# A change to a kernel

A Trainium2 kernel in raw Bass. Each change is traced through the code before it is run; then its result is given, and at the end why.

## The inputs

The reference program's inputs, by name, type and shape:

~~~text
x: float32 [10000, 512]
src: int32 [2500]
dst: int32 [2500]
L0_gnn_W: float32 [512, 512]
L0_gnn_b: float32 [512]
L0_mix_W_in: float32 [512, 512]
L0_mix_b_in: float32 [512]
L0_mix_Wq: float32 [64, 32]
L0_mix_Wk: float32 [64, 32]
L0_mix_Wv: float32 [64, 64]
L0_mix_W_out: float32 [512, 512]
L0_mix_b_out: float32 [512]
L0_ffn_Wg: float32 [512, 8]
L0_ffn_W1: float32 [8, 512, 32]
L0_ffn_b1: float32 [8, 32]
L0_ffn_W2: float32 [8, 32, 512]
L0_ffn_b2: float32 [8, 512]
L0_ffn_ln_g: float32 [512]
L0_ffn_ln_b: float32 [512]
L0_ffn_out_g: float32 [512]
L0_ffn_out_b: float32 [512]
~~~

## The kernel

This version passes the check below. Parts that the changes do not touch are left out, as marked.

~~~python
from contextlib import ExitStack
import concourse.bass as bass
from concourse import mybir
ALU = mybir.AluOpType
ACT = mybir.ActivationFunctionType
AX = mybir.AxisListType
F32 = mybir.dt.float32
F16 = mybir.dt.float16
I32 = mybir.dt.int32
U32 = mybir.dt.uint32
ROP = bass.bass_isa.ReduceOp
P = 128
N, D = 10000, 512
EDGES = 2500
HEADS, HEAD, SLICE = 8, 64, 32
QC = HEADS * SLICE
EXPERTS, HID = 8, 32
HC = EXPERTS * HID
ZC = HC + EXPERTS
KD = D // P
PAIRS = HEADS // 2
TILES = -(-N // P)
# ... lines 23 to 26 left out
ACT_SCALE = 1024.0
W_TOP = 2.0 ** 14
EXP_MASK = 0x7F800000
SPARE = P
# ... lines 31 to 59 left out
class Mem:
    def __init__(self, nc, stack, lasting):
        self.nc, self.stack, self.lasting, self.own = nc, stack, lasting, []
    def sb(self, name, shape, dt=F32):
        return self.stack.enter_context(self.nc.sbuf_tensor(name, shape, dt))
    def ps(self, name, shape, dt=F32):
        return self.stack.enter_context(self.nc.psum_tensor(name, shape, dt))
    def sem(self, name):
        handle = self.lasting.enter_context(self.nc.semaphore(name))
        self.own.append(handle)
        return handle
    def clear_sems(self):
        for handle in self.own:
            self.nc.gpsimd.sem_clear(handle)
        self.nc.all_engine_barrier()
    def sems(self, name, n):
        return [self.sem(f"{name}{i}") for i in range(n)]
class Arena(Mem):
    def __init__(self, nc, stack, lasting, tensor):
        super().__init__(nc, stack, lasting)
        self.flat, self.at = tensor[:].rearrange("p a b -> p (a b)"), 0
    def sb(self, name, shape, dt=F32):
        count = 1
        for n in shape[1:]:
            count *= n
        words = -(-count * (2 if dt == F16 else 4) // 4)
        view = self.flat[0:shape[0], self.at:self.at + words]
        self.at += words
        if dt != F32:
            view = view.bitcast(dt)
        if len(shape) == 3:
            view = view.rearrange("p (a b) -> p a b", a=shape[1])
        if len(shape) == 4:
            view = view.rearrange("p (a b c) -> p a b c", a=shape[1], b=shape[2])
        return view
class Chain:
    def __init__(self, eng, sem):
        self.eng, self.sem, self.n = eng, sem, 0
    def do(self, ins):
        self.n += 1
        return ins.then_inc(self.sem, 1)
    def settle(self):
        self.eng.wait_ge(self.sem, self.n)
def split(own, nc, jobs):
    for hi, lo, value, scale in jobs:
        own.do(nc.vector.tensor_scalar(hi, value, scale, None, ALU.mult))
    own.settle()
    for hi, lo, value, scale in jobs:
        own.do(nc.vector.scalar_tensor_tensor(lo, value, scale, hi, ALU.mult, ALU.subtract))
def power_of_two(nc, out, value):
    return nc.vector.tensor_scalar(out.bitcast(I32), value.bitcast(I32), EXP_MASK, None, ALU.bitwise_and)
# ... lines 111 to 113 left out
        win = m.sb("p_win", [P, KD, D])
# ... lines 115 to 118 left out
        bcol = m.sb("p_bcol", [P, PAIRS])
# ... lines 120 to 122 left out
        peak = m.sb("p_peak", [P, 2])
        peakb = m.sb("p_peakb", [P, 1])
        peak_all = m.sb("p_peak_all", [P, 2])
        pow2 = m.sb("p_pow2", [P, 2])
# ... lines 127 to 132 left out
        earlier = m.sb("p_earlier", [P, P])
# ... lines 134 to 144 left out
        ps_t = m.ps("pp_t", [P, 2, D])
        ps_w = m.ps("pp_w", [P, 2, D])
# ... lines 147 to 149 left out
        (win_in, wg_in, bd_in, bcol_in, edges_in, dstrow_in, dinv_out, spare_out) = (
            m.sem("p_" + n) for n in ("win_in", "wg_in", "bd_in", "bcol_in", "edges_in", "dstrow_in",
                                      "dinv_out", "spare_out"))
# ... lines 153 to 335 left out
def first_pass(nc, keep, x, h_table, y_table):
    with ExitStack() as st:
        m = Mem(nc, st, keep.lasting)
        X, R = 4, 2
# ... lines 340 to 366 left out
        with nc.Block() as block:
# ... lines 368 to 488 left out
            def _(act):
# ... lines 490 to 500 left out
                def high_q(t):
                    act.wait_ge(q_ps, t.n + 1)
                    nc.scalar.activation(keep.qT_hi[:, t.n, :], ps_q[:, t.slot(R), 0:QC], ACT.Copy,
                                         scale=ACT_SCALE).then_inc(qT_hi_ok, 1)
                def h_rows(t):
# ... lines 506 to 510 left out
                    nc.scalar.activation(hb[:, b, :], ps_h[:, b, :], ACT.Identity,
                                         scale=keep.hcoef[:, bass.ds(t.n, 1)]).then_inc(h_ok, 1)
                over_tiles(act, X, [(0, h_rows), (-3, high_q), (1, high_half), (-1, exponent)])
            @block.tensor
            def _(pe):
                def parts(b):
                    return ((xT_hi, keep.w_hi), (xT_lo, keep.w_hi), (xT_hi, keep.w_lo))
                def h_product(t):
# ... lines 519 to 522 left out
                    for k in range(KD):
                        for n, (xs, ws) in enumerate(parts(b)):
                            last = nc.tensor.matmul(ps_h[:, b, :], xs[:, b, k * P:(k + 1) * P], ws[:, k, D:2 * D],
                                                    start=(k == 0 and n == 0), stop=(k == KD - 1 and n == 2))
                    last.then_inc(h_ps, 1)
                def transposes(t):
# ... lines 529 to 532 left out
                    for k in range(KD):
                        last = nc.tensor.transpose(ps_x[:, b, k * P:(k + 1) * P], xn[:, b, k * P:(k + 1) * P],
                                                   keep.ident[:])
                    last.then_inc(xT_ps, 1)
                def qk_product(t):
# ... lines 538 to 541 left out
                    for k in range(KD):
                        for n, (xs, ws) in enumerate(parts(b)):
                            last = nc.tensor.matmul(ps_qk[:, b, :], xs[:, b, k * P:(k + 1) * P], ws[:, k, 0:D],
                                                    start=(k == 0 and n == 0), stop=(k == KD - 1 and n == 2))
                    last.then_inc(qk_ps, 1)
                def q_transposes(t):
# ... lines 548 to 553 left out
                    for c in range(2):
                        last = nc.tensor.transpose(ps_q[:, b, c * P:(c + 1) * P], qb[:, t.slot(X), c * P:(c + 1) * P],
                                                   keep.ident[:])
                    last.then_inc(q_ps, 1)
# ... lines 558 to 564 stand in the diff
        kmax_all = m.sb("b_kmax_all", [P, QC])
        xb = m.sb("b_x", [P, X, D])
        xs_hi = m.sb("b_x_hi", [P, X, D], F16)
        xs_lo = m.sb("b_x_lo", [P, R, D], F16)
        xn = m.sb("b_xn", [P, X, D])
        shift = m.sb("b_shift", [P, TILES])
        ones = m.sb("b_ones", [P, 1], F16)
        kb = m.sb("b_k", [P, X, QC])
# ... lines 573 to 576 left out
        same = m.sb("b_same", [P, P])
        hsrc = m.sb("b_hsrc", [P, D])
        msg = m.sb("b_msg", [P, D])
        dst_dinv = m.sb("b_dst_dinv", [P, 1])
        index = m.sb("b_index", [P, 3], I32)
        ps_g = m.ps("bp_g", [P, 2, D])
        ps_e = m.ps("bp_e", [P, D])
# ... lines 584 to 594 stand in the diff
            return t.uses(X)
        with nc.Block() as block:
            @block.sync
            def _(sp):
                def load(t):
                    if t.base >= X:
                        sp.wait_ge(xn_ok, t.n + 1 - X)
                    r = t.rows()
                    sp.dma_start(xb[0:r, t.slot(X), :], x[bass.ds(t.n * P, r), :]).then_inc(x_in[t.slot(X)], 16)
                def load_targets(t):
                    if not has_edges(t):
                        return
                    j = etile(t)
                    if t.base >= X:
                        sp.wait_ge(same_ok, j)
                    cols = ETAIL if t.j is None and t.base // X == ETILES - 1 else P
# ... lines 611 to 616 stand in the diff
                nc.gpsimd.partition_all_reduce(kmax_all[:], keep.kmax[:], P, ROP.max).then_inc(kmax_ready, 1)
                def gather(t):
                    if not has_edges(t):
                        return
                    j = etile(t)
                    if t.base >= X:
                        pool.wait_ge(sum_ps, j)
                        pool.wait_ge(msg_ok, j)
                    for n, table in enumerate((keep.src, keep.dst)):
                        nc.gpsimd.tensor_copy(index[:, n:n + 1], table[:, bass.ds(j, 1)]).then_inc(index_ok, 1)
                    pool.wait_ge(index_ok, j * 2 + 2)
                    stand_alone(pool)
                    pool.indirect_dma_start(hsrc[:], None, h_table, bass.IndirectOffsetOnAxis(
                        index[:, 0:1], 0)).then_inc(hsrc_in, 16)
                    stand_alone(pool)
                    pool.indirect_dma_start(dst_dinv[:], None, dinv_table, bass.IndirectOffsetOnAxis(
                        index[:, 1:2], 0)).then_inc(dinv_in, 16)
                def scatter(t):
# ... lines 635 to 637 left out
                    pool.wait_ge(msg_ok, j + 1)
                    if t.base >= X:
                        pool.wait_ge(added, 16 * j)
                    nc.gpsimd.tensor_copy(index[:, 2:3], keep.target[:, bass.ds(j, 1)]).then_inc(target_ok, 1)
                    pool.wait_ge(target_ok, j + 1)
                    stand_alone(pool)
# ... lines 644 to 649 stand in the diff
                nc.vector.memset(ln_act[:], 8.317766166719343).then_inc(ln_ok, 1)
                nc.vector.scalar_tensor_tensor(shift[:], keep.mean[:], -1.0, keep.rstd[:], ALU.mult, ALU.mult
                                               ).then_inc(shift_ok, 1)
                dve.wait_ge(kmax_ready, 1)
                def less_max(t):
                    if t.base >= X:
                        dve.wait_ge(k_lo_ok, t.n + 1 - X)
                    r = t.rows()
                    nc.vector.tensor_tensor(kb[0:r, t.slot(X), :], keep.k[0:r, t.n, :], kmax_all[0:r], ALU.subtract
                                            ).then_inc(less_ok, 1)
# ... lines 660 to 665 left out
                def high_k(t):
                    b = t.slot(R)
                    dve.wait_ge(exp_ok, t.n + 1)
                    if t.base >= R:
                        dve.wait_ge(g_ps, t.n + 1 - R)
# ... lines 671 to 678 left out
                def same_target(t):
# ... lines 680 to 683 left out
                    if t.base >= X:
                        dve.wait_ge(sum_ps, j)
                    nc.vector.tensor_scalar(same[:], dstrow[:], keep.dstf[:, bass.ds(j, 1)],
                                            None, ALU.is_equal).then_inc(same_ok, 1)
                over_tiles(dve, X, [(0, high_k), (0, low_x), (0, low_k), (2, less_max), (1, same_target)])
                dve.wait_ge(g_ps, TILES)
                nc.vector.tensor_scalar(keep.rk[:], ps_s[:, :, 0], ACT_SCALE, None, ALU.mult).then_inc(rk_ok, 1)
# ... lines 691 to 700 stand in the diff
                act.wait_ge(shift_ok, 1)
                def norm(t):
                    q, r = t.slot(X), t.rows()
                    act.wait_ge(x_in[q], 16 * (t.uses(X) + 1))
                    if t.base >= X:
                        act.wait_ge(x_lo_ok, t.n + 1 - X)
                    nc.scalar.activation(xn[0:r, q, :], xb[0:r, q, :], ACT.Identity,
                                         bias=shift[0:r, bass.ds(t.n, 1)], scale=keep.rstd[0:r, bass.ds(t.n, 1)]
                                         ).then_inc(xn_ok, 1)
                def exponent(t):
                    b = t.slot(X)
                    act.wait_ge(less_ok, t.n + 1)
                    r = t.rows()
                    nc.scalar.activation(kb[0:r, b, :], kb[0:r, b, :], ACT.Exp, bias=ln_act[0:r]).then_inc(exp_ok, 1)
                def high_x(t):
                    q = t.slot(X)
                    act.wait_ge(xn_ok, t.n + 1)
                    if t.base >= X:
                        act.wait_ge(g_ps, t.n + 1 - X)
                    r = t.rows()
                    nc.scalar.activation(xs_hi[0:r, q, :], xn[0:r, q, :], ACT.Copy).then_inc(x_hi_ok, 1)
                def message(t):
                    if not has_edges(t):
                        return
                    j = etile(t)
                    act.wait_ge(sum_ps, j + 1)
                    act.wait_ge(dinv_in, 16 * (j + 1))
                    if t.base >= X:
# ... lines 729 to 734 stand in the diff
                    b, r = t.slot(R), t.rows()
                    pe.wait_ge(x_lo_ok, t.n + 1)
                    pe.wait_ge(k_lo_ok, t.n + 1)
                    hi, lo = xs_hi[0:r, t.slot(X), :], xs_lo[0:r, b, :]
                    for c in range(2):
                        cols = slice(c * P, (c + 1) * P)
                        for n, (ks, xs) in enumerate(((k_hi, hi), (k_hi, lo), (k_lo, hi))):
                            last = nc.tensor.matmul(ps_g[:, c, :], ks[0:r, b, cols], xs,
                                                    start=(t.j is None and t.base == 0 and n == 0),
                                                    stop=(t.j is None and t.base == TILES - 1 and n == 2))
                        for n, ks in enumerate((k_hi, k_lo)):
                            last = nc.tensor.matmul(ps_s[:, c, 0:1], ks[0:r, b, cols], ones[0:r],
                                                    start=(t.j is None and t.base == 0 and n == 0),
                                                    stop=(t.j is None and t.base == TILES - 1 and n == 1))
                    last.then_inc(g_ps, 1)
                def sum_edges(t):
# ... lines 751 to 753 left out
                    pe.wait_ge(same_ok, j + 1)
                    pe.wait_ge(hsrc_in, 16 * (j + 1))
                    if t.base >= X:
                        pe.wait_ge(msg_ok, j)
# ... lines 758 to 783 stand in the diff
        peak_all = m.sb("f_peak_all", [P, 5])
        bound = m.sb("f_bound", [P, 4])
        pow2 = m.sb("f_pow2", [P, 4])
# ... lines 787 to 899 stand in the diff
                    for j in (2 * c, 2 * c + 1):
                        last = nc.tensor.matmul(ps_m[:, c, :], u[:, j, :], wvo[:, j, :], start=(j % 2 == 0),
                                                stop=(j % 2 == 1))
                last.then_inc(sem["m_ps"], 1)
# ... lines 904 to 926 stand in the diff
                dve.wait_ge(sem["z_ps"], 1)
                dve.wait_ge(sem["b1_in"], 16)
                own.do(nc.vector.tensor_tensor(f.zbias[:], ps_z[:, 0:ZC], f.zbias[:], ALU.add))
# ... lines 930 to 935 stand in the diff
                    for h in range(2):
                        rows = slice(h * HEAD, (h + 1) * HEAD)
# ... lines 938 to 1005 stand in the diff
        xT_hi = m.sb("c_xT_hi", [P, R, D], F16)
        xT_lo = m.sb("c_xT_lo", [P, R, D], F16)
        zb = m.sb("c_z", [P, R, ZC])
        hb = m.sb("c_h", [P, R, HC])
        hT_hi = m.sb("c_hT_hi", [P, R, HC], F16)
        hT_lo = m.sb("c_hT_lo", [P, R, HC], F16)
        conf3 = m.sb("c_conf3", [P, R, 3, EXPERTS], F16)
# ... lines 1013 to 1032 left out
        ps_z = m.ps("cp_z", [P, D])
# ... lines 1034 to 1043 left out
        sem = {n: m.sem("c_" + n) for n in names}
        with nc.Block() as block:
# ... lines 1046 to 1062 left out
            def _(pe):
                def attention(t):
# ... lines 1065 to 1067 left out
                    for c in range(2):
                        for n, (qs, ms) in enumerate(((keep.qT_hi, f.m_hi), (keep.qT_lo, f.m_hi),
                                                      (keep.qT_hi, f.m_lo))):
                            last = nc.tensor.matmul(ps_a[:, b, :], qs[:, t.n, c * P:(c + 1) * P], ms[:, c, :],
                                                    start=(c == 0 and n == 0), stop=(c == 1 and n == 2))
                    last.then_inc(sem["a_ps"], 1)
                def x2_transposes(t):
# ... lines 1075 to 1077 left out
                    for k in range(KD):
                        last = nc.tensor.transpose(ps_x[:, k * P:(k + 1) * P],
# ... lines 1080 to 1090 left out
                    last.then_inc(sem["z_ps"], 1)
# ... lines 1092 to 1137 left out
                    dve.wait_ge(sem["z_ps"], t.n + 1)
# ... lines 1139 to 1246 left out
                        act.wait_ge(sem["z_ps"], t.n + 1 - R)
# ... lines 1248 to 1282 left out
            def _(pool):
# ... lines 1284 to 1339 left out
                def offset(t):
# ... lines 1341 to 1347 left out
def program(nc, x, src, dst, gnn_W, gnn_b, W_in, b_in, Wq, Wk, Wv, W_out, b_out, Wg, W1, b1, W2, b2, ln_g, ln_b,
            out_g, out_b, out):
    h_table = nc.dram_tensor("h_table", [N, D], F32).ap()
    y_table = nc.dram_tensor("y_table", [N + SPARE, D], F32).ap()
    dinv_table = nc.dram_tensor("dinv_table", [TILES * P, 1], F32).ap()
    keep, f = Namespace(), Namespace()
    with ExitStack() as st:
        keep.lasting = st.enter_context(ExitStack())
        m = Mem(nc, st, keep.lasting)
        keep.ident = m.sb("ident", [P, P])
        keep.mhalf = m.sb("mhalf", [P, 1])
        keep.one = m.sb("one", [P, 1])
        keep.src = m.sb("src_t", [P, ETILES], I32)
        keep.dst = m.sb("dst_t", [P, ETILES], I32)
        keep.dstf = m.sb("dst_f", [P, ETILES])
        keep.target = m.sb("target", [P, ETILES], I32)
        keep.mean = m.sb("mean", [P, TILES])
        keep.rstd = m.sb("rstd", [P, TILES])
        keep.dinv = m.sb("dinv", [P, TILES])
        keep.hcoef = m.sb("hcoef", [P, TILES])
        keep.unscale = m.sb("unscale", [P, 2])
        keep.kmax = m.sb("kmax", [P, QC])
        keep.rk = m.sb("rk", [P, 2])
# ... lines 1371 to 1391 stand in the diff
        f.mhalf2 = m.sb("mhalf2", [P, 2])
# ... lines 1393 to 1405 stand in the diff
        "L0_ffn_b2", "L0_ffn_ln_g", "L0_ffn_ln_b", "L0_ffn_out_g", "L0_ffn_out_b"]
def kernel(**inputs):
    import numpy as np
    import concourse.bacc as bacc
# ... lines 1410 to 1421 left out
~~~

## The check

Each version is built for the chip and then run in the instruction-level simulator with its race detector on. The run must end, and the outputs must be finite and agree with the reference within bounds. A version can fail by a data race, a semaphore race, a deadlock, NaN or inf, wrong values, a read of memory that it has not written, or a refusal by the build. The simulator fills memory that was never written with NaN and refuses most reads of bytes that still belong to an earlier tile.

## Change 1, to the kernel above

~~~diff
--- before.py
+++ after.py
@@ -558,7 +558,7 @@
                 nc.tensor.matmul(ps_q[:, 0, :], keep.ones_b[:], keep.bias16[:], start=True, stop=True
                                  ).then_inc(bias_ps, 1)
                 over_tiles(pe, X, [(0, h_product), (-3, q_transposes), (1, transposes), (0, qk_product)])
-def second_pass(nc, keep, x, dst, h_table, y_table, dinv_table):
+def second_pass(nc, keep, f, x, dst, h_table, y_table, dinv_table, weights):
     with ExitStack() as st:
         m = Mem(nc, st, keep.lasting)
         X, R = 4, 2
@@ -584,11 +584,13 @@
         ps_s = m.ps("bp_s", [P, 2, D])
         x_in = m.sems("b_x_in", X)
         (kmax_in, dstrow_in, kmax_ready, ln_ok, xn_ok, less_ok, exp_ok, x_hi_ok, x_lo_ok, k_hi_ok, k_lo_ok, g_ps,
-         shift_ok, ones_ok, same_ok, hsrc_in, dinv_in, sum_ps, msg_ok, added, g_ok, rk_ok, index_ok, target_ok) = (
+         shift_ok, ones_ok, same_ok, hsrc_in, dinv_in, sum_ps, msg_ok, added, g_ok, rk_ok, index_ok, target_ok,
+         filled, g_ready) = (
             m.sem("b_" + n) for n in (
                 "kmax_in", "dstrow_in", "kmax_ready", "ln_ok", "xn_ok", "less_ok", "exp_ok", "x_hi_ok", "x_lo_ok",
                 "k_hi_ok", "k_lo_ok", "g_ps", "shift_ok", "ones_ok", "same_ok", "hsrc_in", "dinv_in", "sum_ps", "msg_ok",
-                "added", "g_ok", "rk_ok", "index_ok", "target_ok"))
+                "added", "g_ok", "rk_ok", "index_ok", "target_ok", "filled",
+                "g_ready"))
         def has_edges(t):
             return t.base % X == 0
         def etile(t):
@@ -611,6 +613,8 @@
                     sp.dma_start(dstrow[:, 0:cols], dst.rearrange("(a e) -> a e", a=1)[:, bass.ds(j * P, cols)]
                                  .to_broadcast([P, cols])).then_inc(dstrow_in, 16)
                 over_tiles(sp, X, [(2, load_targets), (5, load)])
+                sp.wait_ge(less_ok, f.over_tiles)
+                load_fold_inputs(sp, f, *weights)
             @block.gpsimd
             def _(pool):
                 nc.gpsimd.memset(ones[:], 1.0).then_inc(ones_ok, 1)
@@ -644,6 +648,12 @@
                     pool.indirect_dma_start(y_table, bass.IndirectOffsetOnAxis(index[:, 2:3], 0), msg[:], None,
                                             compute_op=ALU.add).then_inc(added, 16)
                 over_tiles(pool, X, [(2, gather), (-2, scatter)])
+                pool.wait_ge(less_ok, f.over_tiles)
+                for h in range(2):
+                    nc.gpsimd.memset(f.wv[h * HEAD:(h + 1) * HEAD, 1 - h, :], 0.0).then_inc(filled, 1)
+                    pool.wait_ge(filled, h + 1)
+                nc.gpsimd.memset(f.zbias[:, HC:ZC], 0.0).then_inc(filled, 1)
+                pool.wait_ge(filled, 3)
                 pool.wait_ge(added, 16 * ETILES)
             @block.vector
             def _(dve):
@@ -691,10 +701,9 @@
                 dve.wait_ge(rk_ok, 1)
                 nc.vector.reciprocal(keep.rk[:], keep.rk[:]).then_inc(rk_ok, 1)
                 dve.wait_ge(rk_ok, 2)
-                for c in range(2):
-                    nc.vector.tensor_scalar(keep.g[:, c, :], ps_g[:, c, :], keep.rk[:, c:c + 1], None, ALU.mult
-                                            ).then_inc(g_ok, 1)
-                dve.wait_ge(g_ok, 2)
+                nc.vector.tensor_scalar(keep.g[:, 0, :], ps_g[:, 0, :], keep.rk[:, 0:1], None, ALU.mult
+                                        ).then_inc(g_ok, 1)
+                dve.wait_ge(g_ok, 1)
             @block.scalar
             def _(act):
                 act.wait_ge(ln_ok, 1)
@@ -729,6 +738,11 @@
                         act.wait_ge(added, 16 * j)
                     nc.scalar.activation(msg[:], ps_e[:], ACT.Identity, scale=dst_dinv[:]).then_inc(msg_ok, 1)
                 over_tiles(act, X, [(2, norm), (1, high_x), (1, exponent), (-1, message)])
+                act.wait_ge(rk_ok, 2)
+                act.wait_ge(g_ps, TILES)
+                nc.scalar.activation(keep.g[:, 1, :], ps_g[:, 1, :], ACT.Copy, scale=keep.rk[:, 1:2]
+                                     ).then_inc(g_ready, 1)
+                act.wait_ge(g_ready, 1)
             @block.tensor
             def _(pe):
                 def products(t):
@@ -758,26 +772,69 @@
                     nc.tensor.matmul(ps_e[:], same[:], hsrc[:], start=True, stop=True).then_inc(sum_ps, 1)
                 pe.wait_ge(ones_ok, 1)
                 over_tiles(pe, X, [(-1, products), (0, sum_edges)])
-def fold(nc, keep, f, W_in, b_in, Wv, W_out, b_out, gnn_b, Wg, W1, b1, W2, b2, ln_g, ln_b, out_g, out_b):
+def fold_buffers(nc, keep, f, lasting):
     with ExitStack() as st:
-        m = Mem(nc, st, st)
-        win = m.sb("f_win", [P, KD, D])
-        wout = m.sb("f_wout", [P, PAIRS, D])
-        wv = m.sb("f_wv", [P, 2, HEAD])
+        m = Arena(nc, st, lasting, keep.k)
+        f.zbias = m.sb("zbias", [P, ZC])
+        f.gain = m.sb("gain", [P, D])
+        f.offset = m.sb("offset", [P, D])
+        f.b2s = m.sb("b2s", [3 * EXPERTS, D], F16)
+        f.m_hi = m.sb("m_hi", [P, 2, D], F16)
+        f.m_lo = m.sb("m_lo", [P, 2, D], F16)
+        f.w1_hi = m.sb("w1_hi", [P, KD, ZC], F16)
+        f.w1_lo = m.sb("w1_lo", [P, KD, ZC], F16)
+        f.w2_hi = m.sb("w2_hi", [P, 2, D], F16)
+        f.w2_lo = m.sb("w2_lo", [P, 2, D], F16)
+        f.kept = m.at
+        f.win = m.sb("f_win", [P, KD, D])
+        f.wout = m.sb("f_wout", [P, PAIRS, D])
+        f.wv = m.sb("f_wv", [P, 2, HEAD])
+        f.bcol = m.sb("f_bcol", [P, PAIRS])
+        f.row = m.sb("f_row", [SLICE, 2, D])
+        f.w1 = m.sb("f_w1", [P, KD, ZC])
+        f.w2 = m.sb("f_w2", [P, 2, D])
+        f.gcol = m.sb("f_gcol", [P, KD])
+        f.lbcol = m.sb("f_lbcol", [P, KD])
+        f.b2t = m.sb("f_b2t", [EXPERTS, D])
+        f.over_tiles = -(-m.at // QC)
+        f.loaded = m.at
+        f.sem = {n: m.sem("f_" + n) for n in ("win_in", "wout_in", "wv_in", "col_in", "row_in", "w1_in", "w2_in",
+                                              "b2_in", "b1_in", "out_in")}
+def load_fold_inputs(sp, f, W_in, b_in, Wv, W_out, b_out, gnn_b, Wg, W1, b1, W2, b2, ln_g, ln_b, out_g, out_b):
+    sem = f.sem
+    for v, tile in ((ln_b, f.lbcol), (ln_g, f.gcol), (b_in, f.bcol)):
+        sp.dma_start(tile[:], v.rearrange("(k p) -> p k", p=P), allow_slow_non_contiguous=True
+                     ).then_inc(sem["col_in"], 16)
+    for k in range(KD):
+        sp.dma_start(f.w1[:, k, 0:HC].rearrange("p (e j) -> p e j", e=EXPERTS),
+                     W1[:, k * P:(k + 1) * P, :].rearrange("e p j -> p e j")).then_inc(sem["w1_in"], 16)
+    sp.dma_start(f.w1[:, :, HC:ZC], Wg.rearrange("(k p) e -> p k e", p=P)).then_inc(sem["w1_in"], 16)
+    sp.dma_start(f.win[:], W_in.rearrange("(k p) n -> p k n", p=P)).then_inc(sem["win_in"], 16)
+    for h in range(2):
+        sp.dma_start(f.wv[h * HEAD:(h + 1) * HEAD, h, :], Wv).then_inc(sem["wv_in"], 16)
+    sp.dma_start(f.wout[:], W_out.rearrange("(j p) n -> p j n", p=P)).then_inc(sem["wout_in"], 16)
+    sp.dma_start(f.w2[:], W2.rearrange("e j n -> (e j) n").rearrange("(c p) n -> p c n", p=P)
+                 ).then_inc(sem["w2_in"], 16)
+    sp.dma_start(f.b2t[:], b2).then_inc(sem["b2_in"], 16)
+    sp.dma_start(f.zbias[:, 0:HC], b1.rearrange("e j -> (e j)").rearrange("(a n) -> a n", a=1)
+                 .to_broadcast([P, HC])).then_inc(sem["b1_in"], 16)
+    for n, v in enumerate((gnn_b, b_out)):
+        sp.dma_start(f.row[:, n, :], v.rearrange("(a n) -> a n", a=1).to_broadcast([SLICE, D])
+                     ).then_inc(sem["row_in"], 16)
+    for v, tile in ((out_g, f.gain), (out_b, f.offset)):
+        sp.dma_start(tile[:], v.rearrange("(a n) -> a n", a=1).to_broadcast([P, D])
+                     ).then_inc(sem["out_in"], 16)
+def fold(nc, keep, f):
+    with ExitStack() as st:
+        m = Arena(nc, st, keep.lasting, keep.k)
+        m.at = f.loaded
         wvT = m.sb("f_wvT", [P, P])
         wvo = m.sb("f_wvo", [P, PAIRS, D])
-        bcol = m.sb("f_bcol", [P, PAIRS])
         gT = m.sb("f_gT", [P, KD, QC])
         u = m.sb("f_u", [P, PAIRS, P])
         mm = m.sb("f_m", [P, 2, D])
-        row = m.sb("f_row", [SLICE, 2, D])
-        w1 = m.sb("f_w1", [P, KD, ZC])
         w1g = m.sb("f_w1g", [P, KD, ZC])
-        w2 = m.sb("f_w2", [P, 2, D])
-        gcol = m.sb("f_gcol", [P, KD])
-        lbcol = m.sb("f_lbcol", [P, KD])
         lbB = m.sb("f_lbB", [P, KD, P])
-        b2t = m.sb("f_b2t", [EXPERTS, D])
         b2_hi = m.sb("f_b2_hi", [EXPERTS, D], F16)
         b2_lo = m.sb("f_b2_lo", [EXPERTS, D], F16)
         peak = m.sb("f_peak", [P, 5])
@@ -787,113 +844,97 @@
         scale = m.sb("f_scale", [P, 4])
         b2scale = m.sb("f_b2scale", [P, 1])
         iota_i = m.sb("f_iota_i", [P, EXPERTS], I32)
+        m = Mem(nc, st, keep.lasting)
         ps_t = m.ps("fp_t", [P, 2, D])
         ps_u = m.ps("fp_u", [P, D])
         ps_m = m.ps("fp_m", [P, 2, D])
-        ps_v = m.ps("fp_v", [P, D])
         ps_z = m.ps("fp_z", [P, D])
-        ps_w = m.ps("fp_w", [P, D])
-        names = ("win_in", "wout_in", "wv_in", "col_in", "row_in", "w1_in", "w2_in", "b2_in", "b1_in", "out_in",
-                 "b2_copied", "filled", "iota_ok", "wv_filled", "wvT_ps", "wvT_ok", "wvo_ps", "wvo_ok", "gT_ps", "gT_ok",
-                 "u_ps", "u_ok", "m_ps", "m_ok", "lbB_ok", "z_ps", "peaks_ok", "peak_all_ok", "b2_ok", "own",
-                 "ident_ok")
-        sem = {n: m.sem("f_" + n) for n in names}
+        ps_w = m.ps("fp_w", [P, 2, D])
+        names = ("b2_copied", "iota_ok", "wvT_ps", "wvT_ok", "wvo_ps", "wvo_ok", "gT_ps", "gT_ok", "u_ps", "u_ok",
+                 "m_ps", "m_ok", "lbB_ok", "z_ps", "peaks_ok", "peak_all_ok", "m_peak_ok", "m_peak_all_ok",
+                 "m_scale_ok", "m_hi_ok", "w_scale_ok", "w_hi_ok", "b2_ok", "own", "ident_ok")
+        sem = dict(f.sem)
+        sem.update((n, m.sem("f_" + n)) for n in names)
         with nc.Block() as block:
             @block.sync
             def _(sp):
-                sp.dma_start(win[:], W_in.rearrange("(k p) n -> p k n", p=P)).then_inc(sem["win_in"], 16)
-                sp.dma_start(wout[:], W_out.rearrange("(j p) n -> p j n", p=P)).then_inc(sem["wout_in"], 16)
-                sp.wait_ge(sem["wv_filled"], 1)
-                for h in range(2):
-                    sp.dma_start(wv[h * HEAD:(h + 1) * HEAD, h, :], Wv).then_inc(sem["wv_in"], 16)
-                for k in range(KD):
-                    sp.dma_start(w1[:, k, 0:HC].rearrange("p (e j) -> p e j", e=EXPERTS),
-                                 W1[:, k * P:(k + 1) * P, :].rearrange("e p j -> p e j")).then_inc(sem["w1_in"], 16)
-                sp.dma_start(w1[:, :, HC:ZC], Wg.rearrange("(k p) e -> p k e", p=P)).then_inc(sem["w1_in"], 16)
                 sp.wait_ge(sem["b2_ok"], 2)
                 for n, part in enumerate((b2_hi, b2_hi, b2_lo)):
                     sp.dma_start(f.b2s[n * EXPERTS:(n + 1) * EXPERTS, :], part[:]).then_inc(sem["b2_copied"], 16)
                 sp.wait_ge(sem["b2_copied"], 48)
             @block.scalar
             def _(act):
-                act.dma_start(bcol[:], b_in.rearrange("(j p) -> p j", p=P),
-                              allow_slow_non_contiguous=True).then_inc(sem["col_in"], 16)
-                act.dma_start(gcol[:], ln_g.rearrange("(k p) -> p k", p=P),
-                              allow_slow_non_contiguous=True).then_inc(sem["col_in"], 16)
-                act.dma_start(lbcol[:], ln_b.rearrange("(k p) -> p k", p=P),
-                              allow_slow_non_contiguous=True).then_inc(sem["col_in"], 16)
-                for n, v in enumerate((gnn_b, b_out)):
-                    act.dma_start(row[:, n, :], v.rearrange("(a n) -> a n", a=1).to_broadcast([SLICE, D])
-                                  ).then_inc(sem["row_in"], 16)
-                act.dma_start(w2[:], W2.rearrange("e j n -> (e j) n").rearrange("(c p) n -> p c n", p=P)
-                              ).then_inc(sem["w2_in"], 16)
-                act.dma_start(b2t[:], b2).then_inc(sem["b2_in"], 16)
-                act.wait_ge(sem["filled"], 1)
-                act.dma_start(f.zbias[:, 0:HC], b1.rearrange("e j -> (e j)").rearrange("(a n) -> a n", a=1)
-                              .to_broadcast([P, HC])).then_inc(sem["b1_in"], 16)
-                for v, tile in ((out_g, f.gain), (out_b, f.offset)):
-                    act.dma_start(tile[:], v.rearrange("(a n) -> a n", a=1).to_broadcast([P, D])
-                                  ).then_inc(sem["out_in"], 16)
+                for c in range(2):
+                    act.wait_ge(sem["gT_ps"], c + 1)
+                    nc.scalar.activation(gT[:, :, c * P:(c + 1) * P],
+                                         ps_t[:, c, :].rearrange("p (k q) -> p k q", k=KD), ACT.Copy
+                                         ).then_inc(sem["gT_ok"], 1)
                 act.wait_ge(sem["wvT_ps"], 1)
-                nc.scalar.activation(wvT[:], ps_v[:, 0:P], ACT.Copy).then_inc(sem["wvT_ok"], 1)
+                nc.scalar.activation(wvT[:], ps_m[:, 0, 0:P], ACT.Copy).then_inc(sem["wvT_ok"], 1)
                 for j in range(PAIRS):
                     act.wait_ge(sem["wvo_ps"], j + 1)
-                    nc.scalar.activation(wvo[:, j, :], ps_w[:], ACT.Copy).then_inc(sem["wvo_ok"], 1)
+                    nc.scalar.activation(wvo[:, j, :], ps_w[:, j % 2, :], ACT.Copy).then_inc(sem["wvo_ok"], 1)
+                act.wait_ge(sem["w_scale_ok"], 1)
                 for c in range(2):
-                    for k in range(0, KD, 2):
-                        act.wait_ge(sem["gT_ps"], c * 2 + k // 2 + 1)
-                        for kk in (k, k + 1):
-                            nc.scalar.activation(gT[:, kk, c * P:(c + 1) * P],
-                                                 ps_t[:, k // 2, (kk - k) * P:(kk - k + 1) * P],
-                                                 ACT.Copy).then_inc(sem["gT_ok"], 1)
+                    nc.scalar.activation(f.w2_hi[:, c, :], f.w2[:, c, :], ACT.Copy, scale=scale[:, 3:4]
+                                         ).then_inc(sem["w_hi_ok"], 1)
+                for k in range(KD):
+                    nc.scalar.activation(f.w1_hi[:, k, :], w1g[:, k, :], ACT.Copy, scale=scale[:, 1:2]
+                                         ).then_inc(sem["w_hi_ok"], 1)
+                act.wait_ge(sem["m_ps"], 1)
+                nc.scalar.activation(mm[:, 1, :], ps_m[:, 1, :], ACT.Copy).then_inc(sem["m_ok"], 1)
+                act.wait_ge(sem["m_scale_ok"], 1)
+                for c in range(2):
+                    nc.scalar.activation(f.m_hi[:, c, :], mm[:, c, :], ACT.Copy, scale=scale[:, 0:1]
+                                         ).then_inc(sem["m_hi_ok"], 1)
+                act.wait_ge(sem["m_hi_ok"], 2)
                 act.wait_ge(sem["out_in"], 32)
             @block.gpsimd
             def _(pool):
-                nc.gpsimd.memset(wv[:], 0.0).then_inc(sem["wv_filled"], 1)
-                nc.gpsimd.memset(f.zbias[:], 0.0).then_inc(sem["filled"], 1)
                 nc.gpsimd.iota(iota_i[:], [[1, EXPERTS]], base=0, channel_multiplier=0).then_inc(sem["iota_ok"], 1)
                 nc.gpsimd.memset(f.ident16[:], 0.0).then_inc(sem["ident_ok"], 1)
                 pool.wait_ge(sem["ident_ok"], 1)
                 nc.gpsimd.affine_select(out=f.ident16[:], in_=f.ident16[:], compare_op=ALU.not_equal, fill=1.0,
                                         base=0, pattern=[[-1, P]], channel_multiplier=1
                                         ).then_inc(sem["ident_ok"], 1)
-                pool.wait_ge(sem["peaks_ok"], 6)
-                nc.gpsimd.partition_all_reduce(peak_all[:], peak[:], P, ROP.max).then_inc(sem["peak_all_ok"], 1)
+                pool.wait_ge(sem["peaks_ok"], 5)
+                nc.gpsimd.partition_all_reduce(peak_all[:, 1:5], peak[:, 1:5], P, ROP.max
+                                               ).then_inc(sem["peak_all_ok"], 1)
+                pool.wait_ge(sem["m_peak_ok"], 2)
+                nc.gpsimd.partition_all_reduce(peak_all[:, 0:1], peak[:, 0:1], P, ROP.max
+                                               ).then_inc(sem["m_peak_all_ok"], 1)
             @block.tensor
             def _(pe):
-                pe.wait_ge(sem["wv_in"], 32)
-                nc.tensor.transpose(ps_v[:, 0:P], wv[:].rearrange("p h c -> p (h c)"), keep.ident[:]
-                                    ).then_inc(sem["wvT_ps"], 1)
-                pe.wait_ge(sem["wvT_ok"], 1)
-                pe.wait_ge(sem["wout_in"], 16)
-                for j in range(PAIRS):
-                    if j:
-                        pe.wait_ge(sem["wvo_ok"], j)
-                    nc.tensor.matmul(ps_w[:], wvT[:], wout[:, j, :], start=True, stop=True
-                                     ).then_inc(sem["wvo_ps"], 1)
                 for c in range(2):
-                    for k in range(0, KD, 2):
-                        if c:
-                            pe.wait_ge(sem["gT_ok"], k + 2)
-                        for kk in (k, k + 1):
-                            last = nc.tensor.transpose(ps_t[:, k // 2, (kk - k) * P:(kk - k + 1) * P],
-                                                       keep.g[:, c, kk * P:(kk + 1) * P], keep.ident[:])
-                        last.then_inc(sem["gT_ps"], 1)
+                    for k in range(KD):
+                        last = nc.tensor.transpose(ps_t[:, c, k * P:(k + 1) * P],
+                                                   keep.g[:, c, k * P:(k + 1) * P], keep.ident[:])
+                    last.then_inc(sem["gT_ps"], 1)
                 pe.wait_ge(sem["lbB_ok"], 1)
                 pe.wait_ge(sem["w1_in"], 16 * (KD + 1))
                 for k in range(KD):
-                    last = nc.tensor.matmul(ps_z[:, 0:ZC], lbB[:, k, :], w1[:, k, :], start=(k == 0),
+                    last = nc.tensor.matmul(ps_z[:, 0:ZC], lbB[:, k, :], f.w1[:, k, :], start=(k == 0),
                                             stop=(k == KD - 1))
                 last.then_inc(sem["z_ps"], 1)
-                pe.wait_ge(sem["gT_ok"], 2 * KD)
+                pe.wait_ge(sem["wv_in"], 32)
+                nc.tensor.transpose(ps_m[:, 0, 0:P], f.wv[:].rearrange("p h c -> p (h c)"), keep.ident[:]
+                                    ).then_inc(sem["wvT_ps"], 1)
+                pe.wait_ge(sem["gT_ok"], 2)
                 pe.wait_ge(sem["win_in"], 16)
                 for j in range(PAIRS):
                     for k in range(KD):
                         last = nc.tensor.matmul(ps_u[:, j * 2 * SLICE:(j + 1) * 2 * SLICE],
-                                                win[:, k, j * P:(j + 1) * P],
+                                                f.win[:, k, j * P:(j + 1) * P],
                                                 gT[:, k, j * 2 * SLICE:(j + 1) * 2 * SLICE],
                                                 start=(k == 0), stop=(k == KD - 1))
                 last.then_inc(sem["u_ps"], 1)
+                pe.wait_ge(sem["wvT_ok"], 1)
+                pe.wait_ge(sem["wout_in"], 16)
+                for j in range(PAIRS):
+                    if j >= 2:
+                        pe.wait_ge(sem["wvo_ok"], j - 1)
+                    nc.tensor.matmul(ps_w[:, j % 2, :], wvT[:], f.wout[:, j, :], start=True, stop=True
+                                     ).then_inc(sem["wvo_ps"], 1)
                 pe.wait_ge(sem["u_ok"], 2 * PAIRS + 1)
                 pe.wait_ge(sem["wvo_ok"], PAIRS)
                 for c in range(2):
@@ -904,23 +945,23 @@
             @block.vector
             def _(dve):
                 own = Chain(dve, sem["own"])
+                dve.wait_ge(sem["col_in"], 48)
+                nc.vector.tensor_copy(lbB[:], f.lbcol[:].unsqueeze(2).to_broadcast([P, KD, P])
+                                      ).then_inc(sem["lbB_ok"], 1)
                 nc.vector.memset(u[:], 0.0).then_inc(sem["u_ok"], 1)
                 own.do(nc.vector.memset(f.mhalf2[:], -0.5))
                 own.do(nc.vector.memset(peak[:], 0.0))
-                dve.wait_ge(sem["col_in"], 48)
-                nc.vector.tensor_copy(lbB[:], lbcol[:].unsqueeze(2).to_broadcast([P, KD, P])
-                                      ).then_inc(sem["lbB_ok"], 1)
                 dve.wait_ge(sem["w1_in"], 16 * (KD + 1))
                 for k in range(KD):
-                    own.do(nc.vector.tensor_scalar(w1g[:, k, :], w1[:, k, :], gcol[:, k:k + 1], None, ALU.mult))
+                    own.do(nc.vector.tensor_scalar(w1g[:, k, :], f.w1[:, k, :], f.gcol[:, k:k + 1], None, ALU.mult))
                 dve.wait_ge(sem["iota_ok"], 1)
                 own.do(nc.vector.tensor_copy(f.iota[:], iota_i[:]))
                 dve.wait_ge(sem["w2_in"], 16)
                 dve.wait_ge(sem["b2_in"], 16)
                 own.settle()
-                nc.vector.tensor_reduce(peak[:, 2:3], w2[:], AX.XY, ALU.max, apply_absolute_value=True
+                nc.vector.tensor_reduce(peak[:, 2:3], f.w2[:], AX.XY, ALU.max, apply_absolute_value=True
                                         ).then_inc(sem["peaks_ok"], 1)
-                nc.vector.tensor_reduce(peak[0:EXPERTS, 3:4], b2t[:], AX.X, ALU.max, apply_absolute_value=True
+                nc.vector.tensor_reduce(peak[0:EXPERTS, 3:4], f.b2t[:], AX.X, ALU.max, apply_absolute_value=True
                                         ).then_inc(sem["peaks_ok"], 1)
                 nc.vector.tensor_reduce(peak[:, 1:2], w1g[:], AX.XY, ALU.max, apply_absolute_value=True
                                         ).then_inc(sem["peaks_ok"], 1)
@@ -930,6 +971,31 @@
                 own.settle()
                 nc.vector.tensor_reduce(peak[:, 4:5], f.zbias[:], AX.X, ALU.max, apply_absolute_value=True
                                         ).then_inc(sem["peaks_ok"], 1)
+                dve.wait_ge(sem["peaks_ok"], 4)
+                nc.vector.tensor_scalar(peak[:, 1:5], peak[:, 1:5], 1e-25, None, ALU.max
+                                        ).then_inc(sem["peaks_ok"], 1)
+                dve.wait_ge(sem["peak_all_ok"], 1)
+                own.do(nc.vector.tensor_copy(bound[:, 1:2], peak_all[:, 1:2]))
+                own.do(nc.vector.scalar_tensor_tensor(bound[:, 2:3], peak_all[:, 1:2], float(D), peak_all[:, 4:5],
+                                                      ALU.mult, ALU.add))
+                own.settle()
+                own.do(power_of_two(nc, pow2[:, 1:3], bound[:, 1:3]))
+                own.settle()
+                own.do(nc.vector.reciprocal(scale[:, 1:3], pow2[:, 1:3]))
+                own.settle()
+                own.do(nc.vector.tensor_scalar(scale[:, 1:3], scale[:, 1:3], W_TOP, None, ALU.mult))
+                own.settle()
+                own.do(nc.vector.tensor_scalar(bound[:, 3:4], peak_all[:, 3:4], scale[:, 2:3], 1.0 / ACT_SCALE,
+                                               ALU.mult, ALU.mult))
+                own.settle()
+                own.do(nc.vector.tensor_tensor(bound[:, 3:4], bound[:, 3:4], peak_all[:, 2:3], ALU.max))
+                own.settle()
+                own.do(power_of_two(nc, pow2[:, 3:4], bound[:, 3:4]))
+                own.settle()
+                own.do(nc.vector.reciprocal(scale[:, 3:4], pow2[:, 3:4]))
+                own.settle()
+                nc.vector.tensor_scalar(scale[:, 3:4], scale[:, 3:4], W_TOP, None, ALU.mult
+                                        ).then_inc(sem["w_scale_ok"], 1)
                 dve.wait_ge(sem["u_ps"], 1)
                 dve.wait_ge(sem["u_ok"], 1)
                 for j in range(PAIRS):
@@ -938,68 +1004,68 @@
                         at = (2 * (j % 2) + h) * SLICE
                         src_at = (2 * j + h) * SLICE
                         nc.vector.tensor_scalar(u[rows, j, at:at + SLICE], ps_u[rows, src_at:src_at + SLICE],
-                                                bcol[rows, j:j + 1], None, ALU.add).then_inc(sem["u_ok"], 1)
-                dve.wait_ge(sem["row_in"], 32)
-                own.do(nc.vector.tensor_tensor(row[:, 0, :], row[:, 0, :], row[:, 1, :], ALU.add))
-                dve.wait_ge(sem["m_ps"], 1)
-                own.do(nc.vector.tensor_copy(mm[:], ps_m[:]))
-                own.settle()
-                own.do(nc.vector.tensor_tensor(mm[0:SLICE, 0, :], mm[0:SLICE, 0, :], row[:, 0, :], ALU.add))
-                own.settle()
-                nc.vector.tensor_reduce(peak[:, 0:1], mm[:], AX.XY, ALU.max, apply_absolute_value=True
-                                        ).then_inc(sem["peaks_ok"], 1)
-                dve.wait_ge(sem["peaks_ok"], 5)
-                nc.vector.tensor_scalar(peak[:], peak[:], 1e-25, None, ALU.max).then_inc(sem["peaks_ok"], 1)
-                dve.wait_ge(sem["peak_all_ok"], 1)
-                own.do(nc.vector.tensor_copy(bound[:, 0:2], peak_all[:, 0:2]))
-                own.do(nc.vector.scalar_tensor_tensor(bound[:, 2:3], peak_all[:, 1:2], float(D), peak_all[:, 4:5],
-                                                      ALU.mult, ALU.add))
-                own.settle()
-                own.do(power_of_two(nc, pow2[:, 0:3], bound[:, 0:3]))
-                own.settle()
-                own.do(nc.vector.reciprocal(scale[:, 0:3], pow2[:, 0:3]))
-                own.settle()
-                own.do(nc.vector.tensor_scalar(scale[:, 0:3], scale[:, 0:3], W_TOP, None, ALU.mult))
-                own.settle()
-                own.do(nc.vector.tensor_scalar(bound[:, 3:4], peak_all[:, 3:4], scale[:, 2:3], 1.0 / ACT_SCALE,
-                                               ALU.mult, ALU.mult))
-                own.settle()
-                own.do(nc.vector.tensor_tensor(bound[:, 3:4], bound[:, 3:4], peak_all[:, 2:3], ALU.max))
-                own.settle()
-                own.do(power_of_two(nc, pow2[:, 3:4], bound[:, 3:4]))
-                own.settle()
-                own.do(nc.vector.reciprocal(scale[:, 3:4], pow2[:, 3:4]))
-                own.settle()
-                own.do(nc.vector.tensor_scalar(scale[:, 3:4], scale[:, 3:4], W_TOP, None, ALU.mult))
-                own.settle()
+                                                f.bcol[rows, j:j + 1], None, ALU.add).then_inc(sem["u_ok"], 1)
+                dve.wait_ge(sem["w_scale_ok"], 1)
                 own.do(nc.vector.tensor_scalar(b2scale[:], scale[:, 3:4], scale[:, 2:3], 1.0 / ACT_SCALE,
                                                ALU.mult, ALU.mult))
                 own.do(nc.vector.tensor_scalar(f.hscale[:], scale[:, 2:3], 1.0 / ACT_SCALE, None, ALU.mult))
-                own.do(nc.vector.tensor_scalar(f.m_unscale[:], pow2[:, 0:1], 1.0 / (W_TOP * ACT_SCALE), None,
-                                               ALU.mult))
                 own.do(nc.vector.tensor_scalar(f.z_unscale[:], pow2[:, 1:2], 1.0 / (W_TOP * ACT_SCALE), None,
                                                ALU.mult))
                 own.do(nc.vector.tensor_scalar(f.o_unscale[:], pow2[:, 2:3], pow2[:, 3:4],
                                                ACT_SCALE / (W_TOP * W_TOP), ALU.mult, ALU.mult))
                 own.settle()
-                split(own, nc, [(f.m_hi[:, c, :], f.m_lo[:, c, :], mm[:, c, :], scale[:, 0:1]) for c in range(2)]
-                      + [(f.w1_hi[:, k, :], f.w1_lo[:, k, :], w1g[:, k, :], scale[:, 1:2]) for k in range(KD)]
-                      + [(f.w2_hi[:, c, :], f.w2_lo[:, c, :], w2[:, c, :], scale[:, 3:4]) for c in range(2)])
-                own.settle()
-                nc.vector.tensor_scalar(b2_hi[:], b2t[:], b2scale[0:EXPERTS], None, ALU.mult
+                nc.vector.tensor_scalar(b2_hi[:], f.b2t[:], b2scale[0:EXPERTS], None, ALU.mult
                                         ).then_inc(sem["b2_ok"], 1)
                 dve.wait_ge(sem["b2_ok"], 1)
-                nc.vector.scalar_tensor_tensor(b2_lo[:], b2t[:], b2scale[0:EXPERTS], b2_hi[:], ALU.mult,
+                nc.vector.scalar_tensor_tensor(b2_lo[:], f.b2t[:], b2scale[0:EXPERTS], b2_hi[:], ALU.mult,
                                                ALU.subtract).then_inc(sem["b2_ok"], 1)
-                dve.wait_ge(sem["b2_ok"], 2)
+                for c in range(2):
+                    dve.wait_ge(sem["w_hi_ok"], c + 1)
+                    own.do(nc.vector.scalar_tensor_tensor(f.w2_lo[:, c, :], f.w2[:, c, :], scale[:, 3:4],
+                                                          f.w2_hi[:, c, :], ALU.mult, ALU.subtract))
+                for k in range(KD):
+                    dve.wait_ge(sem["w_hi_ok"], k + 3)
+                    own.do(nc.vector.scalar_tensor_tensor(f.w1_lo[:, k, :], w1g[:, k, :], scale[:, 1:2],
+                                                          f.w1_hi[:, k, :], ALU.mult, ALU.subtract))
+                dve.wait_ge(sem["row_in"], 32)
+                own.do(nc.vector.tensor_tensor(f.row[:, 0, :], f.row[:, 0, :], f.row[:, 1, :], ALU.add))
+                own.settle()
+                dve.wait_ge(sem["m_ps"], 1)
+                own.do(nc.vector.tensor_tensor(mm[0:SLICE, 0, :], ps_m[0:SLICE, 0, :], f.row[:, 0, :], ALU.add))
+                for rows in (slice(SLICE, 2 * SLICE), slice(2 * SLICE, P)):
+                    own.do(nc.vector.tensor_copy(mm[rows, 0, :], ps_m[rows, 0, :]))
+                dve.wait_ge(sem["m_ok"], 1)
+                own.settle()
+                nc.vector.tensor_reduce(peak[:, 0:1], mm[:], AX.XY, ALU.max, apply_absolute_value=True
+                                        ).then_inc(sem["m_peak_ok"], 1)
+                dve.wait_ge(sem["m_peak_ok"], 1)
+                nc.vector.tensor_scalar(peak[:, 0:1], peak[:, 0:1], 1e-25, None, ALU.max
+                                        ).then_inc(sem["m_peak_ok"], 1)
+                dve.wait_ge(sem["m_peak_all_ok"], 1)
+                own.do(power_of_two(nc, pow2[:, 0:1], peak_all[:, 0:1]))
+                own.settle()
+                own.do(nc.vector.reciprocal(scale[:, 0:1], pow2[:, 0:1]))
+                own.settle()
+                nc.vector.tensor_scalar(scale[:, 0:1], scale[:, 0:1], W_TOP, None, ALU.mult
+                                        ).then_inc(sem["m_scale_ok"], 1)
+                own.do(nc.vector.tensor_scalar(f.m_unscale[:], pow2[:, 0:1], 1.0 / (W_TOP * ACT_SCALE), None,
+                                               ALU.mult))
+                for c in range(2):
+                    dve.wait_ge(sem["m_hi_ok"], c + 1)
+                    own.do(nc.vector.scalar_tensor_tensor(f.m_lo[:, c, :], mm[:, c, :], scale[:, 0:1],
+                                                          f.m_hi[:, c, :], ALU.mult, ALU.subtract))
+                own.settle()
+        m.own += list(f.sem.values())
         m.clear_sems()
 def third_pass(nc, keep, f, y_table, out):
     with ExitStack() as st:
         m = Mem(nc, st, keep.lasting)
+        a = Arena(nc, st, keep.lasting, keep.k)
+        a.at = f.kept
         X, Y, R = 8, 4, 2
         yb = m.sb("c_y", [P, Y, D])
-        x1 = m.sb("c_x1", [P, X, D])
-        x2 = m.sb("c_x2", [P, X, D])
+        x1 = a.sb("c_x1", [P, X, D])
+        x2 = a.sb("c_x2", [P, X, D])
         ob = m.sb("c_o", [P, R, D])
         nb = m.sb("c_n", [P, R, D])
         square = m.sb("c_square", [P, 2, D])
@@ -1371,21 +1437,6 @@
         keep.qT_hi = m.sb("qT_hi", [P, TILES, QC], F16)
         keep.qT_lo = m.sb("qT_lo", [P, TILES, QC], F16)
         keep.g = m.sb("g", [P, 2, D])
-        with ExitStack() as st2:
-            keep.k = Mem(nc, st2, keep.lasting).sb("k_logits", [P, TILES, QC])
-            with ExitStack() as st3:
-                w3 = Mem(nc, st3, keep.lasting)
-                keep.w_hi = w3.sb("w_hi", [P, KD, 2 * D], F16)
-                keep.w_lo = w3.sb("w_lo", [P, KD, 2 * D], F16)
-                keep.ones_b = w3.sb("ones_b", [64, P], F16)
-                keep.bias16 = w3.sb("bias16", [64, D], F16)
-                prepare(nc, keep, src, dst, gnn_W, W_in, b_in, Wq, Wk, dinv_table, y_table)
-                first_pass(nc, keep, x, h_table, y_table)
-            second_pass(nc, keep, x, dst, h_table, y_table, dinv_table)
-        f.zbias = m.sb("zbias", [P, ZC])
-        f.gain = m.sb("gain", [P, D])
-        f.offset = m.sb("offset", [P, D])
-        f.b2s = m.sb("b2s", [3 * EXPERTS, D], F16)
         f.ident16 = m.sb("ident16", [P, P], F16)
         f.iota = m.sb("iota8", [P, EXPERTS])
         f.hscale = m.sb("hscale", [P, 1])
@@ -1393,13 +1444,19 @@
         f.m_unscale = m.sb("m_unscale", [P, 1])
         f.z_unscale = m.sb("z_unscale", [P, 1])
         f.o_unscale = m.sb("o_unscale", [P, 1])
-        f.m_hi = m.sb("m_hi", [P, 2, D], F16)
-        f.m_lo = m.sb("m_lo", [P, 2, D], F16)
-        f.w1_hi = m.sb("w1_hi", [P, KD, ZC], F16)
-        f.w1_lo = m.sb("w1_lo", [P, KD, ZC], F16)
-        f.w2_hi = m.sb("w2_hi", [P, 2, D], F16)
-        f.w2_lo = m.sb("w2_lo", [P, 2, D], F16)
-        fold(nc, keep, f, W_in, b_in, Wv, W_out, b_out, gnn_b, Wg, W1, b1, W2, b2, ln_g, ln_b, out_g, out_b)
+        keep.k = m.sb("k_logits", [P, TILES, QC])
+        fold_buffers(nc, keep, f, keep.lasting)
+        with ExitStack() as st2:
+            w2 = Mem(nc, st2, keep.lasting)
+            keep.w_hi = w2.sb("w_hi", [P, KD, 2 * D], F16)
+            keep.w_lo = w2.sb("w_lo", [P, KD, 2 * D], F16)
+            keep.ones_b = w2.sb("ones_b", [64, P], F16)
+            keep.bias16 = w2.sb("bias16", [64, D], F16)
+            prepare(nc, keep, src, dst, gnn_W, W_in, b_in, Wq, Wk, dinv_table, y_table)
+            first_pass(nc, keep, x, h_table, y_table)
+        second_pass(nc, keep, f, x, dst, h_table, y_table, dinv_table,
+                    (W_in, b_in, Wv, W_out, b_out, gnn_b, Wg, W1, b1, W2, b2, ln_g, ln_b, out_g, out_b))
+        fold(nc, keep, f)
         third_pass(nc, keep, f, y_table, out)
 _INS = ["x", "src", "dst", "L0_gnn_W", "L0_gnn_b", "L0_mix_W_in", "L0_mix_b_in", "L0_mix_Wq", "L0_mix_Wk",
         "L0_mix_Wv", "L0_mix_W_out", "L0_mix_b_out", "L0_ffn_Wg", "L0_ffn_W1", "L0_ffn_b1", "L0_ffn_W2",
~~~

### Trace

1. Hunks in order.
 - `second_pass` takes `f` and `weights`.
 - It gains semaphores `filled` and `g_ready`.
 - SP, after its loop, waits on `less_ok` and issues the fold loads.
 - Pool, after its loop, fills parts of `f.wv` and `f.zbias`.
 - DVE scales only `keep.g[:, 0, :]`; ACT scales `keep.g[:, 1, :]`.
 - `fold_buffers` lays the fold tiles over `keep.k`; `fold` places its scratch above them.
 - `fold` loses `ps_v`, `ps_w` becomes two banks, the peaks split into a weight part and an m part, and the hi halves of m, w1 and w2 move to ACT.
 - `third_pass` puts `x1` and `x2` in the arena.
 - `program` keeps `keep.k` to the end and allocates the small `f` tiles earlier.

2. Arena sizes in words. Kept tiles: zbias 264, gain 512, offset 512, b2s 256, m_hi 512, m_lo 512, w1_hi 528, w1_lo 528, w2_hi 512, w2_lo 512, so `f.kept` = 4648. Loaded tiles: win 2048, wout 2048, wv 128, bcol 4, row 1024, w1 1056, w2 1024, gcol 4, lbcol 4, b2t 512, so `f.loaded` = 12500. `keep.k` has 79 * 256 = 20224. Fold scratch is 128+2048+1024+512+1024+1056+512+256+256+35 = 6851, ending at 19351, inside. In the third pass, x1 and x2 run from 4648 to 12840, clear of the kept tiles.

3. Can a load overwrite logits not yet read? `f.over_tiles` = ceil(12500/256) = 49, and byte word 12499 lies in tile 48. The reader is `less_max`, which reads `keep.k[0:r, t.n, :]` and increments `less_ok` at completion. At value 49, tiles 0 to 48 are read; tiles 49 to 78 lie above word 12543. DVE alone increments, one per tile up to 79, so the wait is reachable: `sp.wait_ge(less_ok, f.over_tiles)` orders the DMAs and the same wait orders Pool's memsets. The printed second pass has no other reader of `keep.k`; lines 660 to 665 and 671 to 678 are unprinted.

4. Do the memsets and DMAs on one tile collide? `f.wv`: Pool fills `[0:64, 1, :]` and `[64:128, 0, :]`; SP loads `[0:64, 0, :]` and `[64:128, 1, :]`. `zbias`: Pool fills columns 256 to 263, SP loads 0 to 255. All disjoint, and together they cover every element. Pool waits `filled` to 3 before the block ends.

5. DMAs cross the block end in flight. Their semaphores belong to the `m` of `fold_buffers`, and `second_pass` does not clear them. Each is awaited at its full total in fold: col_in 48 (three loads), w1_in 80 (five), wv_in 32, row_in 32, out_in 32, and win, wout, w2, b2, b1 at 16. The Trainium skill's DMA page warns that only the full count shows that data landed; here no partial count is used. They are cleared only after the fold block by `m.own += list(f.sem.values())`.

6. The weights tuple `(W_in, b_in, Wv, W_out, b_out, gnn_b, ...)` follows the signature of `load_fold_inputs` name for name. `bcol` uses `(k p) -> p k` with KD = PAIRS = 4, the same layout as before.

7. The split of `keep.g`. ACT waits `rk_ok` 2 (scale, then reciprocal) and `g_ps` 79, then reads `ps_g[:, 1, :]`. DVE reads `ps_g[:, 0, :]`. A [P, 2, 512] fp32 tensor gives one 2 KiB bank per index, so the two engines use different banks. The PE's last `g_ps` follows the `ps_s` matmuls, and the PSUM page says that matmuls complete in program order. DVE waits `g_ok` 1, which is now the whole count.

8. Is `ACT.Copy` with `scale=keep.rk[:, 1:2]` legal? The printed passing code uses Copy with an immediate and Identity with a [P, 1] scale. The Trainium skill's ScalarE activation-tables page allows scale as a per-partition pointer, though it notes Copy's own operand handling in the back end. Nothing printed refuses it, but this remains some risk. The same form serves `w2_hi`, `w1_hi` and `m_hi`.

9. PSUM in fold: 2+1+2+1+2 = 8 banks, exactly the eight.
 - `ps_t`: PE fills bank c with four transposes, ACT reads it after `gT_ps` c+1; bank 1 may fill while bank 0 is read.
 - `ps_m` bank 0 first holds the wv transpose; ACT copies it, and PE waits `wvT_ok` before the later product.
 - `ps_w`: j = 0, 1 go to fresh banks; j = 2 waits `wvo_ok` 1, j = 3 waits 2, so the bank's last reader has finished.
 - After `m_ps`, DVE reads bank 0 of `ps_m` and ACT bank 1.

10. Does the gT copy have the right shape? Input `ps_t[:, c, :]` viewed [P, 4, 128]; output `gT[:, :, c*P:(c+1)*P]` is [P, 4, 128]. Column block k holds the transpose of `g[:, c, k*128:...]`, so the index is right. PE waits `gT_ok` 2, one per c.

11. Walk for a cycle. PE does the gT transposes, then z needs `lbB_ok`, DVE's first work. The wv transpose and u need ACT's gT copies. ACT then copies wvT and wvo 1 to 4, none needing DVE beyond `lbB_ok`. DVE after z reaches the peaks, and Pool waits `peaks_ok` 5: three reductions, zbias as fourth, the clamp as fifth. DVE then signals `w_scale_ok` without needing ACT or u. ACT continues with w2_hi and w1_hi, `w_hi_ok` to 6; DVE waits 1, 2, then 3 to 6. PE's m product needs `u_ok` 9 = 1 + 8 and `wvo_ok` 4. DVE gives the u additions before its waits on `w_hi_ok`. No cycle appears.

12. The m tail. Row add is settled; bank 0 reaches `mm` in three row blocks starting at 0, 32 and 64, together 128 rows. ACT fills `mm[:, 1, :]` and signals `m_ok`; DVE waits for it and settles, then reduces. `m_peak_ok` reaches 1, then 2 after the clamp; Pool reduces column 0; DVE waits `m_peak_all_ok`. Then scale column 0, `m_scale_ok`, ACT's hi halves, and DVE's lo halves behind `m_hi_ok` 1 and 2.

13. Shared small tiles: ACT reads scale columns 3 and 1 while DVE may later write column 0; Pool reduces peak 1 to 4 while DVE later writes column 0. Bytes are disjoint. `pow2[:, 1:4]` is settled before the unscale factors; `scale[:, 3:4]` is awaited through `w_scale_ok`.

14. Removed waits: DVE's wait for `b2_ok` 2 goes, but SP holds `b2_ok` 2 before copying and then `b2_copied` 48. `b2scale` is settled before `b2_hi`.

15. Space. First and second passes grow by the small tiles, about 312 bytes. The third pass holds `keep.k` at 80896 bytes and qT at 80896, about 7.5 KB of other lasting tiles, and about 31 KB of printed buffers: near 200 KB against about 212,800. Lines 1013 to 1032 are unprinted, so the total cannot be formed. Semaphores of fold now last to the end, 35 of them; the full count is not printed.

16. Forecast. No fault was found. The riskiest new access is the set of DMAs over `keep.k` during the second pass, closed by `sp.wait_ge(less_ok, f.over_tiles)` with 49 tiles covering 12500 words. What remains is a build refusal, through Copy with a pointer scale or through third-pass space. A pass is expected.

Verdict before the run: it passes the check (chance of passing: 82 in 100).

### Result

The version passed the check.

## Why change 1 passed

A near version failed with a data race:

~~~text
RaceCondition: Serialization hazard (Pool instruction with Q7 core 0 writing SBUF partitions 64-79 then Pool instruction with Q7 core 4 writing SBUF partitions 64-79): the earlier instruction is Pool instruction #463 and engine Pool is only synchronized with Pool instructions through #460 when the current instruction issues; two Q7 cores both reading, or both writing, the same 16 SBUF partitions at the same time can corrupt data and hang the Pool engine (seen on trn2 hardware). Make the Pool engine wait for the earlier instruction's completion before it issues the current one.
Earlier instruction:
[cut]
~~~

From that version to this one:

~~~diff
--- before.py
+++ after.py
@@ -652,4 +652,5 @@
                 for h in range(2):
                     nc.gpsimd.memset(f.wv[h * HEAD:(h + 1) * HEAD, 1 - h, :], 0.0).then_inc(filled, 1)
+                    pool.wait_ge(filled, h + 1)
                 nc.gpsimd.memset(f.zbias[:, HC:ZC], 0.0).then_inc(filled, 1)
                 pool.wait_ge(filled, 3)
~~~

The break is in the run of Pool memsets after the loop. With h = 0 the target is `f.wv[0:64, 1, :]`, with h = 1 it is `f.wv[64:128, 0, :]`, and then `f.zbias[:, HC:ZC]` covers all partitions from 0.

The bytes are disjoint, but the cores are not. Q7 cores are counted from the operand's start partition, so in the h = 1 memset core 0 writes partitions 64-79, and in the `zbias` memset core 4 writes them.

The deciding rule is the message's: two Q7 cores both writing the same 16 partitions at the same time is a hazard, and Pool must wait for the earlier completion. The Trainium skill's GPSIMD page adds that consecutive Pool instructions are not a barrier between cores.

`pool.wait_ge(filled, h + 1)` supplies that wait. At h = 1 it needs `filled` at 2, so the second memset is complete before the third issues. The near version lacks only this line, and its message names core 0, then core 4, on partitions 64-79. Instruction #463 is likely the h = 1 memset; the message does not name the source line. The wait at h = 0 does not decide this pair. The simulator's pass shows nothing about a chip run, which was not run.

The trace in hindsight. The forecast was right, but the trace missed the place where the near version broke. Step 4 looked only at bytes and at the final wait on `filled` 3; it never considered which Q7 core writes which partitions, nor the wait inside the loop.

Two steps are false. Step 2 adds "+35 = 6851" and ends the scratch at "19351": the small tiles are 5+5+4+4+4+1+8 = 31 words, so the scratch is 6847 and ends at 19347, still inside 20224. Step 11 says that the wv transpose needs ACT's gT copies and that DVE reaches the peaks after z: PE issues that transpose after `wv_in` 32, before its wait on `gT_ok`, and DVE makes three of the four weight reductions before it waits on `z_ps`. The finding that there is no cycle stands.

The pass settles, for the build and the simulator, the doubts of steps 8 and 15: `ACT.Copy` with a pointer scale, SBUF space and the semaphore count. Step 3 and step 15 rested partly on left-out lines, as both said.

To carry over. When consecutive Pool compute instructions start at different partitions, map each Q7 core from the operand's start partition and look for a completion wait wherever two cores reach the same 16 partitions, even if the bytes are disjoint.
